# A change to a kernel

A Trainium2 kernel in raw Bass. Each change is traced through the code before it is run; then its result is given, and at the end why.

## The inputs

From the reference program:

~~~python
kernel_name = 'mk_vit_tower_d2_tok_img256_r4_cf2a62'
~~~

The reference program's inputs, by name, type and shape:

~~~text
x: float32 [4, 64, 64, 64]
L0_tok_qkv_w: float32 [192, 64]
L0_tok_qkv_b: float32 [192]
L0_tok_proj_w: float32 [64, 64]
L0_tok_proj_b: float32 [64]
L0_attn_W_qkv: float32 [192, 64]
L0_attn_W_proj: float32 [64, 64]
L0_attn_b_proj: float32 [64]
L0_attn_temperature: float32 [1]
L0_ffn_route_id: int32 [64]
L0_ffn_Wi: float32 [128, 64]
L0_ffn_bi: float32 [128]
L0_ffn_Wr: float32 [2, 16, 128, 128]
L0_ffn_br: float32 [2, 16, 128]
L0_ffn_Ws: float32 [2, 1, 128, 128]
L0_ffn_bs: float32 [2, 1, 128]
L0_ffn_Wo: float32 [64, 128]
L0_ffn_bo: float32 [64]
L1_attn_Wqkv: float32 [64, 192]
L1_attn_bqkv: float32 [192]
L1_ffn_weight: float32 [1, 8, 64, 64]
L1_ffn_proj_w: float32 [8, 64]
L1_ffn_proj_b: float32 [8]
L1_ffn_scale: float32 [1, 1, 64]
~~~

## The kernel

This version passes the check below. Parts that the changes do not touch are left out, as marked.

~~~python
from contextlib import ExitStack
import numpy as np
import concourse.bass as bass
from concourse import mybir
F32 = mybir.dt.float32
BF16 = mybir.dt.bfloat16
I32 = mybir.dt.int32
ALU = mybir.AluOpType
ACT = mybir.ActivationFunctionType
AX = mybir.AxisListType
P = 128
B, H, W, C = 4, 64, 64, 64
NH, HD = 8, 8
TOK = B * H * W
TILES = TOK // P
WIN = 8
QP = 4
NQ = QP * QP
HALF = 3
KS = QP + 2 * HALF
NKL = KS * KS
NKT = WIN * WIN
NC = W // QP
# ... lines 24 to 26 left out
LEAD = 5
# ... lines 28 to 41 left out
    for first, n in ((3, QP), (7, 3), (0, 3)):
        order += [r * KS + first + k for r in range(KS) for k in range(n)]
    return order
def shape_tables():
# ... lines 46 to 48 left out
    half = HD // 2
    freq = (1.0 / 10000.0 ** (np.arange(0, half, 2, dtype=np.float32) / half)).astype(np.float32)
    _, use, d = head_rows()
# ... lines 52 to 56 left out
    scale = np.where(use < 2, np.float32(HD ** -0.5), np.float32(1.0))[:, None]
    t["cos"] = (cos * scale).astype(np.float32)
    t["sin"] = (sin * scale).astype(np.float32)
    own = (np.arange(P)[:, None] == np.arange(P)[None, :] + 2 * HD) & (use < 2)[None, :]
# ... lines 61 to 67 left out
    keys = np.zeros((2, C, 8, KS, KS), np.float32)
# ... lines 69 to 82 left out
    far = np.abs(np.arange(KS)[:, None] - HALF - np.arange(QP)[None, :]) > HALF
# ... lines 84 to 105 left out
def build(nc, a, out):
    ctx = ExitStack()
    with ctx:
# ... lines 109 to 112 left out
        bank = {n: ctx.enter_context(nc.psum_tensor("ps_" + n, [P, 512], F32)) for n in ("T", "J1", "AV", "OT")}
# ... lines 114 to 119 left out
        q_mask, ones_h = sb("q_mask", [P, NH]), sb("ones_h", [P, 4, 32])
# ... lines 121 to 124 left out
        key_shift, head_row = sb("key_shift", [P, P]), sb("head_row", [P, 2])
# ... lines 126 to 146 left out
        q_block, v_patch = tile_a, tile_b[0:NKL, :, :].rearrange("k a (p c) -> k a p c", c=C)
        key_st, key_patch, key_rows = sb("key_st", [P, 2, KS * W + 8]), sb("key_patch", [P, 2, 8 * NKL]), sb("key_rows", [P, 2, 8 * NKL])
        q_st = sb("q_st", [P, 2, P])
# ... lines 150 to 191 left out
        def times(count, most=None):
            if isinstance(count, int):
                return max(min(count, most) if most else count, 0) + 1
            return count + 1
# ... lines 196 to 198 left out
        T1 = named("tok", "x_in0", "x_in1", "qk_ps", "rope_mul", "rope", "k_ps", "k_sb", "v_ps", "v_sb", "max_ps", "max_done", "top_ps", "top_sb",
                   "scores", "exp_done", "av_done", "rec_done", "attn_out", "proj", "h_done")
        T2 = named("loc", "q_in0", "q_in1", "k_in0", "k_in1", "edge_in0", "edge_in1", "v_in0", "v_in1", "q_block", "k_patch", "max_ps", "max_done", "maxT", "negmax",
                   "scores", "exp_done", "sums", "av_done", "rec_done", "picked", "attn_out", "proj", "h_done")
# ... lines 203 to 209 left out
        def credited(count):
            return count + 1 + CREDIT
        s_tok = [bank["S0"], bank["S1"], bank["J2"], bank["MX"]]
        k_tok = [tile_a[:, par, :].rearrange("k (w n) -> k w n", w=WIN) for par in range(2)]
# ... lines 214 to 254 left out
        def pairs(eng, part, end=1):
# ... lines 256 to 267 left out
        NT = TOK // 512
        NS = TOK // 256
        def value_rows(i, group):
            first, n = ((0, QP), (1, 3), (NC - 1, 3))[group]
            src = v_d[bass.ds(i * (QP * W) + GUARD + first, NC), :]
            return bass.AP(src.tensor, src.offset, [[W * C, KS], [NC * C, n], [1, NC * C]])
        def value_keys(par, group):
            at, n = ((0, QP), (QP * KS, 3), (7 * KS, 3))[group]
            return v_patch[at:at + KS * n, par, :, :].rearrange("k a c -> k (a c)")
        block = ctx.enter_context(nc.Block())
        @block.sync
        def _(sp):
            loads = [(ident[:, :], a["ident"]), (cos[:, :], a["cos"]), (sin[:, :], a["sin"]), (w_qk[:, :], a["w_qk"]),
                     (b_qk[:, :], a["b_qk"]), (w_v1[:, :], a["w_v1"]), (w_p1[:, :], a["w_p1"]), (w_p1_rows[:, :, :], a["w_p1_rows"]),
                     (b_v1[:, :], a["b_v1"]), (top_rows[:, :, :], a["top_rows"]), (key_shift[:, :], a["key_shift"]), (head_row[:, :], a["head_row"])]
            later = [(q_mask[:, :], a["q_mask"]), (ones_h[:, :, :], a["ones_h"]), (q_rows[:, :], a["q_rows"]), (m_sb[:, :], a["m_init"]),
                     (decay[:, :], a["decay"]), (decay_q[:, :], a["decay_q"]), (key_rows[:, 0, :], a["key_rows"]),
                     (key_rows[:, 1, :], a["key_rows"]), (decay_k[:, :], a["decay_k"]), (w_kq2[:, :], a["w_kq2"]), (w_v2[:, :], a["w_v2"]),
                     (w_p2[:, :], a["w_p2"]), (head_mask[:, :], a["head_mask"]), (bias2[:, :], a["b_p2"].broadcast_to((P, C))), (temp[:, :], a["temp"].broadcast_to((P, 1))),
                     (w_i[:, :], a["w_i"]), (b_i[:, :], a["b_i"]), (shared[:, :, :], a["shared"]), (w_o[:, :], a["w_o"]),
                     (b_o[:, :], a["b_o"].broadcast_to((P, C))), (w_qT[:, :], a["w_qT"]), (w_kT[:, :], a["w_kT"]), (w_v3[:, :], a["w_v3"]),
                     (w_gate[:, :], a["w_gate"]), (b_gate[:, :], a["b_gate"]), (lane_mask[:, :], a["lane_mask"]), (spread_f[:, :], a["spread"]),
                     (lane_sum_f[:, :], a["lane_sum"]), (half_sum_f[:, :], a["half_sum"]), (scale_bc[:, :], a["scale"].broadcast_to((P, C))), (route_i[:, :], a["route"]), (keep[:, :, :], a["keep"]),
                     (experts[:, :, 0:NEXP, :], a["experts"])]
            assert len(loads) == NFIRST and len(later) == NLATER
            def x_in(i, par):
                sp.wait_ge(T1["v_ps"], times(i - 1))
                sp.dma_start(xT[:, par, :], a["x"][bass.ds(i, 1), :, :].rearrange("a r n -> (a r) n")).then_inc(T1["x_in%d" % par], 16)
# ... lines 296 to 300 left out
            for n, (dst, src) in enumerate(later):
# ... lines 302 to 304 left out
            with sp.Fori(2, NT // 2) as j:
# ... lines 306 to 311 left out
            def store_rows(m, par):
                at = bass.ds(m * (QP * W) + EDGES, QP * W)
                sp.wait_ge(L["k_sb"], times(m + 1))
# ... lines 315 to 318 left out
                sp.dma_start(q_d[bass.ds(m, 1), :, :].rearrange("t (x c) n -> c (t x) n", c=C),
                             q_sb[C:P, par, :].rearrange("c (a n) -> c a n", n=P)).then_inc(L["stored%d" % par], 16)
                sp.wait_ge(L["v_sb"], times(m + 1))
                settle(sp)
                sp.dma_start(v_d[at, :].rearrange("(p t) c -> p (t c)", t=2), v_sb[:, par, :, :].rearrange("p t c -> p (t c)")).then_inc(L["stored%d" % par], 16)
            def stored(pair, par):
# ... lines 325 to 334 stand in the diff
            def edge_in(i, par):
                sp.wait_ge(T2["scores"], credited((i - 1) * 2))
                settle(sp)
                sp.dma_start(key_rows[EDGE[0]:C + EDGE[1] + 1, par, :], a["edge"][bass.ds(i, 1), :, :].rearrange("a x n -> (a x) n")).then_inc(T2["edge_in%d" % par], 16)
# ... lines 339 to 346 left out
            def strip(j, par):
                i = j * 2 + par
                flat = isinstance(i, int)
                edge_in(i, par)
                if not flat or i + 2 < NS:
                    stored(j + 1, par)
                if not flat or i + 1 < NS:
                    keys_in(i + 1, 1 - par)
                if not flat or i + 3 < NS:
# ... lines 356 to 359 left out
            def weights_in(i):
                sp.wait_ge(FF["hid_sb"], times(i * 3))
                settle(sp)
                e = sp.value_load(route_x[0:1, bass.ds(i, 1)], min_val=0, max_val=NEXP)
                sp.dma_start(w_exp[:, :, :], experts[:, :, bass.ds(e, 1), :].rearrange("p l a n -> p l (a n)")).then_inc(FF["w_in"], 16)
            def store(i):
                sp.wait_ge(BN["y"], times(i + 1))
                settle(sp)
                sp.dma_start(o_v[:, bass.ds(i * 2, 2), :], yo[:, :, :]).then_inc(BN["stored"], 16)
            def spread_in(g, par):
                sp.wait_ge(BN["xg"], times(g + 1))
                sp.wait_ge(BN["w_ps"], times((g - 1) * 8))
                for part in range(3):
                    for n in range(4):
                        sp.dma_start(x_parts[par][32 * part:32 * (part + 1), 1024 * n:1024 * (n + 1)], xg[32 * n:32 * (n + 1), :]).then_inc(BN["x_in"], 16)
            def strips(j, par):
                if not isinstance(j, int) or j < NS:
# ... lines 377 to 382 left out
            sp.wait_ge(T2["h_done"], times(NS))
            sp.dma_start(w_bin, a["w_bin"]).then_inc(s_gate_w, 16)
            staggered(sp, strips)
            sp.wait_ge(BN["stored"], times(16 * NS))
        @block.gpsimd
        def _(gp):
# ... lines 389 to 397 left out
            for n, (dst, value) in enumerate(fills):
# ... lines 399 to 402 left out
            def tok_turned(i, par):
                gp.wait_ge(T1["rope_mul"], times((i + 1) * 2))
                gp.wait_ge(T1["scores"], times(i - 1))
# ... lines 406 to 410 left out
            gp.tensor_tensor(shared[:, :, 0:HID], shared[:, :, 0:HID],
                             ident[:, :].rearrange("p (a n) -> p a n", a=1).broadcast_to((P, NLAY, P)), ALU.add).then_inc(s_shared, 1)
            gp.wait_ge(s_shared, 1)
            for l in range(NLAY):
                tok_turned(4 + l, l % 2)
                if l:
                    gp.wait_ge(s_prep, l)
                gp.tensor_tensor(experts[:, l, :, :], experts[:, l, :, :],
                                 shared[:, l, :].rearrange("p (a n) -> p a n", a=1).broadcast_to((P, NEXP + 1, HID + 1)), ALU.add).then_inc(s_prep, 1)
            with gp.Fori(3, NT // 2) as j:
# ... lines 421 to 430 stand in the diff
                gp.wait_ge(q["veps"], times(i + 1))
                gp.tensor_tensor(rstd[:, :], veps[:, :], minus_half[:, 0:veps.shape[1]], ALU.pow).then_inc(q["rstd"], 1)
            def pre_std(m):
                gp.wait_ge(L["xn"], times(m * 2))
# ... lines 435 to 439 left out
                gp.tensor_tensor(shift[:, :], minus_mean[:, :], rstd[:, :], ALU.mult).then_inc(L["shift"], 1)
            def norm_and_bias(m):
                pre_std(m)
                bias_rows(m)
            def bias_rows(m):
                gp.wait_ge(L["xn"], times((m + 1) * 2))
# ... lines 446 to 479 stand in the diff
            gp.wait_ge(T2["h_done"], times(NS))
            gp.memset(tile_a[PARTS:P, :, :], 0.0).then_inc(s_clear, 1)
            gp.wait_ge(s_clear, 1)
            gp.memset(tile_b[PARTS:P, :, :], 0.0).then_inc(s_clear, 1)
            gp.wait_ge(s_clear, 2)
            def strips(j, par):
# ... lines 486 to 488 left out
                if e is not None:
# ... lines 490 to 492 left out
                    gp.tensor_tensor(h[:, bass.ds(e * 2, 2), :], h[:, bass.ds(e * 2, 2), :],
                                     b_o[:, :].rearrange("p (a c) -> p a c", a=1).broadcast_to((P, 2, C)), ALU.add).then_inc(FF["biased"], 1)
# ... lines 495 to 498 left out
        def _(pe):
            pe.sem_inc(T2["scores"], CREDIT)
# ... lines 501 to 508 left out
            def tok_qk(i, pair, par):
                pe.wait_ge(T1["x_in%d" % par], times((pair + 1) * 16))
                pe.wait_ge(T1["rope_mul"], times(i * 2))
                pe.wait_ge(T1["k_sb"], times(i * 4))
                settle(pe)
                pe.matmul(bank["T"][:, :], w_qk[0:C, :], xT[0:C, par, :], start=True, stop=True)
                pe.matmul(bank["J1"][:, :], w_qk[C:P, :], xT[C:P, par, :], start=True, stop=True).then_inc(T1["qk_ps"], 1)
            def tok_keys(i, par):
                pe.wait_ge(T1["rope"], times(i + 1))
                settle(pe)
                for half, name in enumerate(("T", "J1")):
                    at = slice(256 * half, 256 * (half + 1))
                    pe.matmul(bank[name][:, at], key_shift[:, :], rot[:, par, at], start=True, stop=True).then_inc(T1["k_ps"], 1)
            def tok_v(i, par):
                pe.wait_ge(T1["v_sb"], times(i * 4))
                pe.wait_ge(T1["h_done"], times(i - 2))
                settle(pe)
                for p in range(4):
                    for ab in range(2):
                        for e in range(2):
                            at = 256 + (p * 2 + ab) * 32
                            mm = pe.matmul(bank["OT"][rows_of(e), at:at + 32], xT[rows_of(e), par, window(ab, p)], w_v1[rows_of(e), 32 * e:32 * (e + 1)],
                                           start=True, stop=True)
                mm.then_inc(T1["v_ps"], 1)
            def tok_max(i, par, g):
                pe.wait_ge(T1["k_sb"], times((i + 1) * 4))
                pe.wait_ge(T1["exp_done"], times((i - 1) * 4 + 2 * g + 2))
                settle(pe)
                for p in range(4):
                    for ab in range(2):
                        for j in (2 * g, 2 * g + 1):
                            r = slice(32 * j, 32 * (j + 1))
                            mm = pe.matmul(s_tok[j][C * ab:C * (ab + 1), p * P:(p + 1) * P],
                                           top_half(rot[r, par, window(ab, p)]),
                                           top_half(k_tok[par][r, 4 * ab + p, :]),
# ... lines 544 to 549 left out
            def tok_scores(i, par):
                pe.wait_ge(T1["top_sb"], times(i + 1))
                settle(pe)
                for p in range(4):
                    for j in range(4):
                        r = slice(32 * j, 32 * (j + 1))
                        pe.matmul(s_tok[j][:, p * P:(p + 1) * P], top_half(top_rows[r, p, :]), top1_T[r, :], start=True, stop=False)
                    for ab in range(2):
                        at = slice((p * 2 + ab) * NKT, (p * 2 + ab + 1) * NKT)
                        for j in range(4):
                            r = slice(32 * j, 32 * (j + 1))
                            mm = pe.matmul(s_tok[j][:, at], k_tok[par][r, 4 * ab + p, :], rot[r, par, window(ab, p)], start=False, stop=ab == 1)
                mm.then_inc(T1["scores"], 1)
            def tok_values(i, par):
# ... lines 564 to 571 left out
                for p in range(4):
                    for ab in range(2):
                        for j in range(4):
                            at = slice((p * 2 + ab) * NKT, (p * 2 + ab + 1) * NKT)
                            mm = pe.matmul(bank["AV"][32 * j:32 * (j + 1), p * NKT:(p + 1) * NKT], v_tok[par][:, p, ab, j, :], prob1[:, j, at],
                                           start=ab == 0, stop=ab == 1)
                mm.then_inc(T1["av_done"], 1)
            def tok_project(i):
                pe.wait_ge(T1["attn_out"], times(i + 1))
                pe.wait_ge(T1["v_sb"], times((min(i + 3, NT) if isinstance(i, int) else i + 3) * 4))
                pe.wait_ge(T1["h_done"], times(i))
                settle(pe)
                for y in range(4):
                    for y2 in range(2):
                        for ab in range(2):
                            at = 32 * (2 * y2 + ab)
                            mm = pe.matmul(bank["OT"][at:at + 32, y * C:(y + 1) * C], aT1[:, 32 * (2 * y + y2):32 * (2 * y + y2 + 1)],
                                           w_p1_rows[:, ab, :], start=True, stop=True)
                mm.then_inc(T1["proj"], 1)
            def tok(j, par):
                i = j * 2 + par
# ... lines 593 to 610 stand in the diff
            tok_v(0, 0)
            tok_max(0, 0, 0)
# ... lines 613 to 618 stand in the diff
            def pre_turn(m):
                pe.wait_ge(L["xn"], times((m + 1) * 2))
                pe.wait_ge(L["xT_sb"], times(m))
                settle(pe)
                for t in range(2):
                    mm = pe.transpose(bank["T"][0:C, 256 + t * P:256 + (t + 1) * P], xn[:, t, :], ident[:, :])
                mm.then_inc(L["xT_ps"], 1)
            def pre_values(m, par):
                pe.wait_ge(L["xT_sb"], times(m + 1))
                pe.wait_ge(L["v_sb"], times(m))
                settle(pe)
                for t in range(2):
                    mm = pe.matmul(bank["OT"][:, 256 + t * C:256 + (t + 1) * C], xnp[:, par, :].rearrange("c (n t) -> c t n", t=2)[:, t, :], w_v2[:, :], start=True, stop=True)
                mm.then_inc(L["v_ps"], 1)
            def pre_keys(m, par, added):
                pe.wait_ge(L["k_sb"], times(m))
                pe.wait_ge(L["q_sb"], times(m))
                pe.wait_ge(T2["h_done"], times(added))
                settle(pe)
# ... lines 638 to 646 stand in the diff
                n = 4 * NKL
                for x in range(2):
                    pe.matmul(m_loc[x][:, 0:n], top_half(q_rows[rows_of(x), :]), top_half(key_rows[rows_of(x), par, g * n:(g + 1) * n]), start=True, stop=False)
                for u in range(4):
                    for x in range(2):
                        at = 4 * g + u
                        mm = pe.matmul(m_loc[x][:, u * NKL:(u + 1) * NKL], top_half(q_block[rows_of(x), par, at * P:(at + 1) * P]),
                                       top_half(key_patch[rows_of(x), par, at * NKL:(at + 1) * NKL]), start=False, stop=u == 3)
                mm.then_inc(T2["max_ps"], 1)
            def turn_maxima(i, turned):
# ... lines 657 to 659 left out
                pe.transpose(bank["T"][:, 0:P], m_sb[:, :], ident[:, :]).then_inc(T2["maxT"], 1)
            def scores(j, par, g):
                i = j * 2 + par
                if g == 0:
                    pe.wait_ge(T2["negmax"], times(i + 1))
                pe.wait_ge(T2["exp_done"], times(i * 4 + 2 * g))
                settle(pe)
                for u in range(4):
                    for x in range(2):
                        at = 4 * g + u
                        pe.matmul(s_loc[x][0:NKL, u * P:(u + 1) * P], top_half(key_rows[rows_of(x), par, at * NKL:(at + 1) * NKL]), mT[rows_of(x), par, :],
                                  start=True, stop=False)
                    for x in range(2):
                        at = 4 * g + u
                        mm = pe.matmul(s_loc[x][0:NKL, u * P:(u + 1) * P], key_patch[rows_of(x), par, at * NKL:(at + 1) * NKL],
                                       q_block[rows_of(x), par, at * P:(at + 1) * P], start=False, stop=True)
                mm.then_inc(T2["scores"], 1)
            def values(j, par, g):
# ... lines 678 to 684 left out
                sums = bank["OT"][:, 0:P].rearrange("m (r p c) -> m p r c", r=QP, c=QP)
                attn = bank["AV"][:, :].rearrange("m (a r p c) -> m p a r c", a=4, r=QP, c=QP)
                for hd in range(4):
                    for x in range(2):
                        for e in range(2):
                            m = slice(32 * (2 * x + e), 32 * (2 * x + e + 1))
                            at = prob1[0:NKL, 2 * g + x, :].rearrange("k (p h r c) -> k h p r c", p=4, h=NH, r=QP)[:, 4 * e + hd, :, :, :]
# ... lines 692 to 694 left out
                for u in range(4):
                    for x in range(2):
                        for e in range(2):
                            m = slice(32 * (2 * x + e), 32 * (2 * x + e + 1))
                            at = prob1[0:NKL, 2 * g + x, u * P + C * e:u * P + C * (e + 1)].rearrange("k (a r c) -> k a r c", a=4, r=QP)
                            mm = pe.matmul(attn[m, 4 * g + u, :, :, :], v_patch[:, par, 8 * x + 4 * g + u, 32 * e:32 * (e + 1)], at, start=True, stop=True)
                mm.then_inc(T2["av_done"], 1)
            def project(i, taken):
                pe.wait_ge(L["k_sb"], times(taken))
                pe.wait_ge(L["q_sb"], times(taken))
                pe.wait_ge(T2["attn_out"], times(i + 1))
                pe.wait_ge(T2["h_done"], times(i))
                settle(pe)
                for t in range(2):
                    for r in (2 * t, 2 * t + 1):
                        for x in range(2):
                            at = C * (r % 2) + 32 * x
                            mm = pe.matmul(bank["J1"][at:at + 32, t * C:(t + 1) * C], aT1[rows_of(x), 32 * r:32 * (r + 1)], w_p2[rows_of(x), :], start=True, stop=True)
                mm.then_inc(T2["proj"], 1)
            def front():
                for m in range(LEAD):
                    pre_turn(m)
                    pre_values(m, m % 2)
# ... lines 718 to 720 left out
                turn_maxima(0, LEAD)
            def strip(j, par):
                i = j * 2 + par
                m = ahead(j, par)
                first, last = isinstance(i, int) and i == 0, isinstance(i, int) and i == NS - 1
                scores(j, par, 0)
                if not last:
# ... lines 728 to 738 stand in the diff
                if m is not None:
                    pre_keys(m, 1 - par, i)
                if not last:
                    turn_maxima(i + 1, made(j, par))
                values(j, par, 1)
            strips_ahead(pe, front, strip)
            project(NS - 1, NS)
            pe.matmul(bank["AV"][:, C:C + P], w_qT[:, :], w_kT[:, :], start=True, stop=True).then_inc(s_qk, 1)
            def strips(j, par):
                f, r, g, n, q, p = (inside(j - k) for k in (1, 2, 4, 5, 6, 7))
                turns = min(max(j, 0), NSTRIP + 3) if isinstance(j, int) else j
                def weights(k, half, d):
                    settle(pe)
                    for oh in range(2):
                        for a in range(2):
                            at = (2 * (k % 2) + a) * 4 + k // 2
                            mm = pe.matmul(d[:, a * 512 + oh * 256:a * 512 + (oh + 1) * 256], w_parts[:, at, oh, :, :].rearrange("r i o -> r (i o)"),
                                           x_parts[half][:, at * 256:(at + 1) * 256], start=True, stop=True)
# ... lines 757 to 762 left out
                def reduce(q, pair):
                    if pair == 0:
                        signed(q, 0)
                    signed(q, 2 * pair + 1)
                    settle(pe)
                    for k in (2 * pair, 2 * pair + 1):
# ... lines 769 to 772 left out
                if q is not None:
                    if isinstance(q, int) and q == 0:
# ... lines 775 to 780 left out
                if f is not None or g is not None:
# ... lines 782 to 790 left out
                    for t in range(2):
                        mm = pe.transpose(bank["T"][:, t * P:(t + 1) * P], xn_fg[:, t, :], ident[:, :])
# ... lines 793 to 799 left out
                if f is not None or g is not None:
# ... lines 801 to 806 left out
                    if f is not None:
                        pe.matmul(bank["J1"][:, 0:256], w_i[0:C, :], xfgT[0:C, :], start=True, stop=True).then_inc(FF["hid_ps"], 1)
                    if g is not None:
                        pe.matmul(bank["T"][:, 0:256], w_gate[C:P, :], xfgT[C:P, :], start=True, stop=True).then_inc(BN["g_ps"], 1)
# ... lines 811 to 820 left out
                if f is not None:
# ... lines 822 to 824 left out
                    pe.matmul(bank["J1"][:, 0:256], w_exp[:, 0, 0:HID], hidT[:, 0, :], start=True, stop=True).then_inc(FF["hid_ps"], 1)
# ... lines 826 to 851 left out
                if f is not None:
                    pe.wait_ge(FF["hid_sb"], times(f * 3 + 2))
                    settle(pe)
                    pe.matmul(bank["J1"][:, 0:256], w_exp[:, 1, 0:HID], hidT[:, 1, :], start=True, stop=True).then_inc(FF["hid_ps"], 1)
                if g is not None:
# ... lines 857 to 859 left out
                    if isinstance(g, int) and g == 0:
# ... lines 861 to 879 left out
                if f is not None:
                    pe.wait_ge(FF["hid_sb"], times(f * 3 + 3))
                    settle(pe)
                    for t in range(2):
                        mm = pe.matmul(bank["J1"][:, t * C:(t + 1) * C], hidT[:, 2, t * P:(t + 1) * P], w_o[:, :], start=True, stop=True)
# ... lines 885 to 897 left out
                if n is not None:
                    if isinstance(n, int) and n == 0:
# ... lines 900 to 908 left out
        def _(act):
# ... lines 910 to 912 left out
            def tok_v(i, par):
                act.wait_ge(T1["v_ps"], times(i + 1))
                act.wait_ge(T1["av_done"], times(i - 1))
                for ab in range(2):
                    for e in range(2):
# ... lines 918 to 923 stand in the diff
                act.wait_ge(T1["top_ps"], times(i + 1))
# ... lines 925 to 935 stand in the diff
            act.wait_ge(s_const, NCONST)
            def pre_norm(m):
                _, mv, _, rstd = ln_sb["pre"]
                act.wait_ge(L["shift"], times(m + 1))
                act.wait_ge(L["xT_ps"], times(m))
                settle(act)
                for t in range(2):
                    act.activation(xn[:, t, :], h[:, bass.ds(m * 2 + t, 1), :].rearrange("p a c -> p (a c)"), ACT.Identity,
                                   bias=shift[:, t:t + 1], scale=rstd[:, t:t + 1]).then_inc(L["xn"], 1)
            def pre_turned(m, par):
                act.wait_ge(L["xT_ps"], times(m + 1))
                act.wait_ge(L["kq_ps"], times(m - 1))
                act.activation(xnp[0:C, par, :].rearrange("c (r b q) -> c r b q", r=QP, b=QP),
                               bank["T"][0:C, 256:512].rearrange("c (r q b) -> c r b q", r=QP, b=QP), ACT.Copy).then_inc(L["xT_sb"], 1)
            def pre_values(m, pair, par):
                act.wait_ge(L["v_ps"], times(m + 1))
                act.wait_ge(L["stored%d" % par], times(pair * 48))
                act.activation(v_sb[:, par, :, :], bank["OT"][:, 256:384].rearrange("p (t c) -> p t c", t=2), ACT.Copy).then_inc(L["v_sb"], 1)
            def pre_keys(m, pair, par):
                act.wait_ge(L["kq_ps"], times(m + 1))
                act.wait_ge(L["stored%d" % par], times(pair * 48))
                act.activation(kpad[:, par, :], bank["J1"][0:C, 256:512], ACT.Copy).then_inc(L["k_sb"], 1)
            def neg_max(i, par):
                act.wait_ge(T2["maxT"], times(i + 1))
                act.activation(mT[:, par, :], bank["T"][:, 0:P], ACT.Copy, scale=-1.0).then_inc(T2["negmax"], 1)
            def front():
                act.wait_ge(T1["h_done"], times(NT))
                pre_norm(0)
                for m in range(LEAD):
                    pre_turned(m, m % 2)
                    pre_norm(m + 1)
                    pre_values(m, m // 2, m % 2)
                    pre_keys(m, m // 2, m % 2)
                neg_max(0, 0)
                act.wait_ge(T1["av_done"], times(NT))
# ... lines 971 to 975 left out
            def values_in(i, par, group):
                act.wait_ge(T2["av_done"], credited((i - 1) * 2))
                settle(act)
                act.dma_start(value_keys(par, group), value_rows(i, group)).then_inc(T2["v_in%d" % par], 16)
            def strip(j, par):
                i = j * 2 + par
                m = ahead(j, par)
                more = not isinstance(i, int) or i + 1 < NS
                nxt = made(j, par)
                nxt = nxt if not isinstance(nxt, int) or nxt < NS else None
                def weights(g):
                    act.wait_ge(T2["scores"], credited(i * 2 + g + 1))
                    act.wait_ge(T2["av_done"], credited((i - 1) * 2 + g + 1))
# ... lines 989 to 993 left out
                if not isinstance(i, int) or i + 2 < NS:
# ... lines 995 to 1010 left out
            def strips(j, par):
# ... lines 1012 to 1022 left out
                if f is not None or g is not None:
                    act.wait_ge(FF["xT_ps"], times(j))
                    act.activation(xfgT[:, :], bank["T"][:, 0:256], ACT.Copy).then_inc(FF["xT_sb"], 1)
                if g is not None:
                    act.wait_ge(BN["x_ps"], times(g))
                    act.activation(xs[:, :], bank["T"][:, 0:256], ACT.Sign).then_inc(BN["xs"], 1)
                if q is not None:
                    sign(2)
                if f is not None:
                    act.wait_ge(FF["hid_ps"], times(f * 3 + 1))
                    act.activation(hidT[:, 0, :], bank["J1"][:, 0:256], ACT.Relu, bias=b_i[:, 0:1]).then_inc(FF["hid_sb"], 1)
# ... lines 1034 to 1038 left out
                if f is not None:
                    act.wait_ge(FF["hid_ps"], times(f * 3 + 2))
                    act.activation(hidT[:, 1, :], bank["J1"][:, 0:256], ACT.Relu, bias=w_exp[:, 0, HID:HID + 1]).then_inc(FF["hid_sb"], 1)
# ... lines 1042 to 1048 left out
                if f is not None:
                    act.wait_ge(FF["hid_ps"], times(f * 3 + 3))
                    act.activation(hidT[:, 2, :], bank["J1"][:, 0:256], ACT.Relu, bias=w_exp[:, 1, HID:HID + 1]).then_inc(FF["hid_sb"], 1)
# ... lines 1052 to 1056 left out
        def _(dve):
# ... lines 1058 to 1068 left out
            def normalize(name, q, i, src, dst, turned, count):
# ... lines 1070 to 1072 left out
                for t in range(mv.shape[1]):
                    s = src(t)
                    d = dst(t)
                    if len(d.shape) == 3:
                        s = s.rearrange("p (a c) -> p a c", a=1).broadcast_to((P, 2, C))
                    dve.tensor_scalar(d, s, mv[:, t, 0:1], rstd[:, t:t + 1], ALU.subtract, ALU.mult).then_inc(q["xn"], 1)
            def rows(t0, n):
                return h[:, bass.ds(t0, n), :]
            def row(t0):
                return lambda t: h[:, bass.ds(t0 + t, 1), :].rearrange("p a c -> p (a c)")
# ... lines 1083 to 1087 left out
            def routes():
# ... lines 1089 to 1093 left out
                dve.scalar_tensor_tensor(out=route_ok[:, :], in0=route_i[:, :], scalar=float(NEXP), in1=route_ok[:, :], op0=ALU.is_lt, op1=ALU.mult).then_inc(s_route, 1)
                dve.wait_ge(s_route, 2)
                dve.scalar_tensor_tensor(out=route_f[:, :], in0=route_i[:, :], scalar=-float(NEXP), in1=route_ok[:, :], op0=ALU.add, op1=ALU.mult).then_inc(s_parts, 1)
                dve.wait_ge(s_parts, 2)
                dve.tensor_scalar(route_x[:, :], route_f[:, :], float(NEXP), None, ALU.add).then_inc(s_route, 1)
            def tok_rope(i, par):
                dve.wait_ge(T1["qk_ps"], times(i + 1))
# ... lines 1101 to 1114 stand in the diff
                dve.tensor_tensor(rows(i * 4, 4), bank["OT"][:, 0:256].rearrange("p (t c) -> p t c", t=4),
                                  bias1[:, :].rearrange("p (a c) -> p a c", a=1).broadcast_to((P, 4, C)), ALU.add).then_inc(T1["h_done"], 1)
            def tok_normalize(i):
                dve.wait_ge(T1["av_done"], times(i + 1))
                dve.reciprocal(rec1[:, :], bank["AV"][:, 256:512]).then_inc(T1["rec_done"], 1)
                dve.wait_ge(T1["rec_done"], times(i + 1))
                dve.wait_ge(T1["proj"], times(i))
                dve.tensor_tensor(aT1[:, 0:256].rearrange("r (y p x) -> r p y x", y=WIN, p=4),
                                  bank["AV"][:, 0:256].rearrange("r (p y x) -> r p y x", p=4, y=WIN),
                                  rec1[:, :].rearrange("r (p y x) -> r p y x", p=4, y=WIN), ALU.mult).then_inc(T1["attn_out"], 1)
            def tok_max(i):
                dve.wait_ge(T1["top_ps"], times(i))
                for j in range(4):
                    dve.wait_ge(T1["max_ps"], times(i * 2 + j // 2 + 1))
                    dve.tensor_reduce(top1[:, j, 0:NH], s_tok[j][:, :].rearrange("q (w k) -> q w k", k=NKT), AX.X, ALU.max).then_inc(T1["max_done"], 1)
            def tok(j, par):
                i = j * 2 + par
# ... lines 1132 to 1151 stand in the diff
                dve.wait_ge(L["shift"], times(m))
                moments("pre", L, m, row(m * 2))
                dve.tensor_scalar(minus_mean[:, :], ln_sb["pre"][1][:, :, 0], -1.0, None, ALU.mult).then_inc(L["minus_mean"], 1)
            def pre_queries(m, pair, par):
                dve.wait_ge(L["kq_ps"], times(m + 1))
                dve.wait_ge(L["stored%d" % par], times(pair * 48))
                dve.tensor_scalar(q_sb[C:P, par, :].rearrange("c (p r w) -> c p r w", p=16, r=QP),
                                  bank["J1"][C:P, 256:512].rearrange("c (r w p) -> c p r w", p=16, r=QP),
                                  temp[C:P, :], float(HD ** -0.5), ALU.mult, ALU.mult).then_inc(L["q_sb"], 1)
# ... lines 1161 to 1166 left out
            def weigh(i):
                dve.wait_ge(T2["sums"], times(i + 1))
                dve.reciprocal(rec2[:, :], bank["OT"][:, 0:P]).then_inc(T2["rec_done"], 1)
                dve.wait_ge(T2["av_done"], credited((i + 1) * 2))
                dve.wait_ge(T2["proj"], times(i))
                settle(dve)
                for hd in range(4):
                    src, own = bank["AV"][:, hd * P:(hd + 1) * P], head_mask[:, hd:hd + 1]
                    if hd == 0:
                        dve.tensor_scalar(aT1[:, 0:P], src, own, None, ALU.mult).then_inc(T2["picked"], 1)
                    else:
                        dve.wait_ge(T2["picked"], times(i * 4 + hd))
                        settle(dve)
                        dve.scalar_tensor_tensor(out=aT1[:, 0:P], in0=src, scalar=own, in1=aT1[:, 0:P], op0=ALU.mult, op1=ALU.add).then_inc(T2["picked"], 1)
                dve.wait_ge(T2["rec_done"], times(i + 1))
                dve.wait_ge(T2["picked"], times(i * 4 + 4))
                settle(dve)
                dve.tensor_tensor(aT1[:, 0:P], aT1[:, 0:P], rec2[:, :], ALU.mult).then_inc(T2["attn_out"], 1)
            def residual(i):
                dve.wait_ge(L["biased"], times(i + 1))
                dve.wait_ge(T2["proj"], times(i + 1))
                dve.tensor_tensor(rows(i * 2, 2), bank["J1"][:, 0:128].rearrange("p (t c) -> p t c", t=2), rows(i * 2, 2), ALU.add).then_inc(T2["h_done"], 1)
            def front():
                pre_moments(0)
                pre_moments(1)
                for m in range(LEAD):
                    if m + 2 <= LEAD:
                        pre_moments(m + 2)
# ... lines 1195 to 1197 left out
            def strip(j, par):
                i = j * 2 + par
                m = ahead(j, par)
                nxt = made(j, par)
                more = not isinstance(nxt, int) or nxt < NS
# ... lines 1203 to 1212 stand in the diff
                    pre_queries(m, j + 2 + par, 1 - par)
                weigh(i)
            strips_ahead(dve, front, strip)
            residual(NS - 1)
            dve.wait_ge(T2["h_done"], times(NS))
            def add_rows(i, ps, q):
                dve.tensor_tensor(rows(i * 2, 2), bank[ps][:, 0:128].rearrange("p (t c) -> p t c", t=2), rows(i * 2, 2), ALU.add).then_inc(q["h_done"], 1)
            def gate_weights(j):
                if j == 0:
                    dve.tensor_copy(spread[:, :], spread_f[:, :]).then_inc(s_placed, 1)
                    dve.tensor_copy(lane_sum[:, 0, :], lane_sum_f[:, :]).then_inc(s_placed, 1)
                    dve.tensor_scalar(lane_sum[:, 1, :], lane_sum_f[:, :], 1.0 / TINY, None, ALU.mult).then_inc(s_placed, 1)
# ... lines 1225 to 1241 left out
                if j in (3, 4):
                    for lane in (2 * j - 6, 2 * j - 5):
                        dve.tensor_scalar(w_parts[0:PARTS, :, :, lane, :], w_sel.rearrange("p (n h o) -> p n h o", n=16, h=2),
                                          lane_mask[0:PARTS, lane:lane + 1], None, ALU.mult).then_inc(s_placed, 1)
            def strips(j, par):
                e, f, r, b, g, q, p = (inside(j - k) for k in (0, 1, 2, 3, 4, 6, 7))
                turns = min(max(j, 0), NSTRIP + 3) if isinstance(j, int) else j
# ... lines 1249 to 1252 left out
                if r is not None:
# ... lines 1254 to 1256 left out
                    dve.tensor_scalar(kd3[:, 0, 0:C + 1], xn_r[:, 0, 0:C + 1], decay_k[:, :], None, ALU.mult).then_inc(RT["kd"], 1)
                    dve.tensor_scalar(kd3[:, 1, 0:C + 1], xn_r[:, 1, 0:C + 1], decay_k[:, :], keep[:, 0, bass.ds(r, 1)], ALU.mult, ALU.mult).then_inc(RT["kd"], 1)
# ... lines 1259 to 1261 left out
                if g is not None:
                    dve.wait_ge(BN["g_ps"], times(g + 1))
                    dve.wait_ge(BN["xg"], times(g))
                    dve.tensor_scalar(gates[:, :], bank["T"][:, 0:256], b_gate[:, 0:1], 0.0, ALU.add, ALU.is_gt).then_inc(BN["gates"], 1)
# ... lines 1266 to 1271 left out
                if r is not None:
                    dve.wait_ge(RT["uv_ps"], times(r + 1))
                    dve.tensor_tensor(ud3[:, :], bank["OT"][:, 0:256], decay_q[:, :], ALU.mult).then_inc(RT["ud"], 1)
                if p is not None:
                    dve.wait_ge(BN["y_ps"], times(p + 1))
                    dve.wait_ge(BN["y"], times(p))
                    dve.tensor_tensor(ys[:, :, :], bank["T"][:, 256:256 + 2 * C].rearrange("p (t c) -> p t c", t=2),
                                      scale_bc[:, :].rearrange("p (a c) -> p a c", a=1).broadcast_to((P, 2, C)), ALU.mult).then_inc(BN["ys"], 1)
# ... lines 1280 to 1283 left out
                if g is not None:
# ... lines 1285 to 1287 left out
                    dve.tensor_tensor(xg[:, :].rearrange("r (n t) -> r n t", n=4), ring(5, par)[:, :].rearrange("r (n t) -> r n t", n=4),
                                      gates[:, :].rearrange("r (a t) -> r a t", a=1).broadcast_to((P, 4, 256)), ALU.mult).then_inc(BN["xg"], 1)
# ... lines 1290 to 1293 left out
                if r is not None:
                    dve.wait_ge(RT["s_ps"], times(r + 1))
                    dve.wait_ge(RT["state"], times(r * 2))
                    dve.scalar_tensor_tensor(out=state[:, 2 * par + 1, :], in0=state[:, 2 * par, :], scalar=float(ALPHA ** P),
                                             in1=bank["OT"][:, 384:384 + C], op0=ALU.mult, op1=ALU.add).then_inc(RT["state"], 1)
                    dve.tensor_tensor(sd3[:, :, :], bank["OT"][:, 0:256].rearrange("p (t n) -> p t n", t=2),
                                      decay[:, :].rearrange("p (a n) -> p a n", a=1).broadcast_to((P, 2, P)), ALU.mult).then_inc(RT["sd"], 1)
                    dve.wait_ge(RT["state"], times(r * 2 + 1))
                    settle(dve)
                    dve.scalar_tensor_tensor(out=state[:, (2 * par + 2) % 4, :], in0=state[:, 2 * par + 1, :], scalar=keep[:, 1, bass.ds(r, 1)],
                                             in1=bank["OT"][:, 384 + C:512], op0=ALU.mult, op1=ALU.add).then_inc(RT["state"], 1)
                if f is not None:
# ... lines 1306 to 1308 left out
                    dve.tensor_tensor(rows(f * 2, 2), bank["J1"][:, 0:128].rearrange("p (t c) -> p t c", t=2), rows(f * 2, 2), ALU.add).then_inc(FF["h_done"], 1)
# ... lines 1310 to 1329 left out
    j, use, d = head_rows()
# ... lines 1331 to 1369 left out
~~~

## The check

Each version is built for the chip and then run in the instruction-level simulator with its race detector on. The run must end, and the outputs must be finite and agree with the reference within bounds. A version can fail by a data race, a semaphore race, a deadlock, NaN or inf, wrong values, a read of memory that it has not written, or a refusal by the build. The simulator fills memory that was never written with NaN and refuses most reads of bytes that still belong to an earlier tile. The race detector takes semaphore waits and drains, with what follows from them, as order. Queue order serves between TensorE's matmuls and transposes, except in the row-tile case below; on another engine it does not order a compute instruction's write after an earlier compute instruction's read, whatever the distance. It also counts as data races, when nothing orders them, two engines on one PSUM bank and 32-partition quadrant, reads included; two matmuls from different row tiles of one tiling mode into one bank and quadrant; and two Pool instructions in which different Q7 cores both read or both write the same 16 partitions, the cores being counted from each operand's start partition. A wait on an engine's compute instruction covers its earlier compute instructions. Most reads of SBUF or PSUM bytes last written under another tensor's name are refused, padding included.

## Change 1, to the kernel above

~~~diff
--- before.py
+++ after.py
@@ -325,10 +325,10 @@
                 sp.wait_ge(L["stored%d" % par], times((pair + 1) * 48))
                 settle(sp)
             def keys_in(i, par):
-                sp.wait_ge(T2["q_block"], times(i - 1))
+                sp.wait_ge(T2["q_block"], times((i - 1) * 2))
                 settle(sp)
                 sp.dma_start(q_st[:, par, :], q_d[bass.ds(i, 1), :, :].rearrange("a r n -> (a r) n")).then_inc(T2["q_in%d" % par], 16)
-                sp.wait_ge(T2["k_patch"], times((i - 1) * 2))
+                sp.wait_ge(T2["k_patch"], times((i - 1) * 4))
                 settle(sp)
                 for x in range(2):
                     sp.dma_start(key_st[rows_of(x), par, :], k_d[:, bass.ds(i * (QP * W) + GUARD - 8 + 8 * x, KS * W + 8)]).then_inc(T2["k_in%d" % par], 16)
@@ -421,10 +421,10 @@
                 tok_turned(j * 2, 0)
                 tok_turned(j * 2 + 1, 1)
             gp.wait_ge(s_prep, NLAY)
-            def patches(buf):
+            def patches(buf, part):
                 v = buf
-                near = bass.AP(v.tensor, v.offset + 8, [list(v.ap[0]), [1, 8], [NC, QP * KS]])
-                far = bass.AP(v.tensor, v.offset + 9, [list(v.ap[0]), [1, 8], [NC - 2, 2], [W, KS], [NC, 3]])
+                near = bass.AP(v.tensor, v.offset + 8 + 4 * part, [list(v.ap[0]), [1, 4], [NC, QP * KS]])
+                far = bass.AP(v.tensor, v.offset + 9 + 4 * part, [list(v.ap[0]), [1, 4], [NC - 2, 2], [W, KS], [NC, 3]])
                 return near, far
             def inv_std(name, q, i):
                 _, _, veps, rstd = ln_sb[name]
@@ -446,34 +446,38 @@
                 settle(gp)
                 gp.tensor_tensor(h[:, bass.ds(m * 2, 2), :], h[:, bass.ds(m * 2, 2), :],
                                  bias2[:, :].rearrange("p (a c) -> p a c", a=1).broadcast_to((P, 2, C)), ALU.add).then_inc(L["biased"], 1)
-            def strip_patches(i, pair, par):
+            def strip_patches(i, pair, par, part):
+                own = slice(4 * part, 4 * (part + 1))
                 gp.wait_ge(T2["q_in%d" % par], times((pair + 1) * 16))
-                gp.wait_ge(T2["scores"], credited((i - 1) * 2))
+                gp.wait_ge(T2["scores"], credited((i - 1) * 2 - 1 + part))
                 settle(gp)
-                gp.tensor_tensor(q_block[:, par, :].rearrange("c (p h q) -> c p h q", h=NH, q=NQ),
-                                 q_st[:, par, :].rearrange("c (p a q) -> c p a q", a=1, q=NQ).broadcast_to((P, 8, NH, NQ)),
-                                 q_mask[:, :].rearrange("c (a h e) -> c a h e", a=1, e=1).broadcast_to((P, 8, NH, NQ)),
+                gp.tensor_tensor(q_block[:, par, :].rearrange("c (p h q) -> c p h q", h=NH, q=NQ)[:, own, :, :],
+                                 q_st[:, par, :].rearrange("c (p a q) -> c p a q", a=1, q=NQ)[:, own, :, :].broadcast_to((P, 4, NH, NQ)),
+                                 q_mask[:, :].rearrange("c (a h e) -> c a h e", a=1, e=1).broadcast_to((P, 4, NH, NQ)),
                                  ALU.mult).then_inc(T2["q_block"], 1)
                 gp.wait_ge(T2["k_in%d" % par], times((pair + 1) * 32))
                 settle(gp)
-                keys = key_patch[:, par, :].rearrange("c (p n) -> c p n", p=8)
-                near, far = patches(key_st[:, par, :])
+                keys = key_patch[:, par, :].rearrange("c (p n) -> c p n", p=8)[:, own, :]
+                near, far = patches(key_st[:, par, :], part)
                 gp.tensor_copy(keys[:, :, 0:QP * KS], near).then_inc(T2["k_patch"], 1)
                 gp.tensor_copy(keys[:, :, QP * KS:NKL].rearrange("c p (b r w) -> c p b r w", b=2, r=KS), far).then_inc(T2["k_patch"], 1)
             def front():
                 for m in range(LEAD + 1):
                     norm_and_bias(m)
                 gp.wait_ge(T1["scores"], times(NT))
-                strip_patches(0, 0, 0)
-                strip_patches(1, 0, 1)
+                for i in range(2):
+                    strip_patches(i, 0, i, 0)
+                    strip_patches(i, 0, i, 1)
             def strip(j, par):
                 i = j * 2 + par
                 m = made(j, par)
                 nxt = not isinstance(i, int) or i + 2 < NS
+                if nxt:
+                    strip_patches(i + 2, j + 1, par, 0)
                 if not isinstance(m, int) or m < NS:
                     pre_std(m)
                 if nxt:
-                    strip_patches(i + 2, j + 1, par)
+                    strip_patches(i + 2, j + 1, par, 1)
                 if not isinstance(m, int) or m < NS:
                     bias_rows(m)
             strips_ahead(gp, front, strip)
@@ -593,18 +597,17 @@
                 last = isinstance(i, int)
                 more = not last or i + 1 < NT
                 tok_top(i)
-                if more:
-                    tok_v(i + 1, 1 - par)
-                tok_scores(i, par)
+                if not last or i > 1:
+                    tok_project(i - 2)
                 if more:
                     tok_keys(i + 1, 1 - par)
-                if not last or i:
-                    tok_project(i - 1)
+                tok_scores(i, par)
+                if not last or i + 2 < NT:
+                    tok_qk(i + 2, j + 1, par)
                 if more:
                     tok_max(i + 1, 1 - par, 0)
+                    tok_v(i + 1, 1 - par)
                     tok_max(i + 1, 1 - par, 1)
-                if not last or i + 2 < NT:
-                    tok_qk(i + 2, j + 1, par)
                 tok_values(i, par)
             tok_qk(0, 0, 0)
             tok_keys(0, 0)
@@ -613,6 +616,7 @@
             tok_max(0, 0, 1)
             tok_qk(1, 0, 1)
             pairs(pe, tok)
+            tok_project(NT - 2)
             tok_project(NT - 1)
             pe.wait_ge(s_later, 16 * NLATER)
             pe.wait_ge(s_const, NCONST)
@@ -638,9 +642,9 @@
                 pe.matmul(bank["J1"][:, 256:512], w_kq2[:, :], xnp[:, par, :], start=True, stop=True).then_inc(L["kq_ps"], 1)
             def peak(j, par, g):
                 i = j * 2 + par
+                pe.wait_ge(T2["q_block"], times(i * 2 + g + 1))
+                pe.wait_ge(T2["k_patch"], times(i * 4 + 2 * g + 2))
                 if g == 0:
-                    pe.wait_ge(T2["q_block"], times(i + 1))
-                    pe.wait_ge(T2["k_patch"], times((i + 1) * 2))
                     pe.wait_ge(T2["edge_in%d" % par], times((j + 1) * 16))
                 pe.wait_ge(T2["max_done"], times(i * 4 + 2 * g))
                 settle(pe)
@@ -728,11 +732,11 @@
                     peak(*after(j, par), 0)
                 if m is not None:
                     pre_turn(m)
-                if not first:
-                    project(i - 1, min(i + LEAD, NS) if isinstance(i, int) else i + LEAD)
                 if m is not None:
                     pre_values(m, 1 - par)
                 scores(j, par, 1)
+                if not first:
+                    project(i - 1, min(i + LEAD, NS) if isinstance(i, int) else i + LEAD)
                 if not last:
                     peak(*after(j, par), 1)
                 values(j, par, 0)
@@ -918,6 +922,14 @@
                         at = HD * (2 * e + ab)
                         act.activation(v_tok[par][rows_of(e), :, ab, :, at:at + HD],
                                        bank["OT"][rows_of(e), 256:512].rearrange("k (p s h d) -> k p s h d", p=4, s=2, d=HD)[:, :, ab, :, :], ACT.Copy).then_inc(T1["v_sb"], 1)
+            def tok_keys(i, par):
+                act.wait_ge(T1["scores"], times(i - 1))
+                for half, name in enumerate(("T", "J1")):
+                    act.wait_ge(T1["k_ps"], times(i * 2 + half + 1))
+                    for e in range(2):
+                        act.activation(k_tok[par][:, 4 * half:4 * (half + 1), NKT * e:NKT * (e + 1)],
+                                       bank[name][:, 256 * half:256 * (half + 1)].rearrange("r (w k) -> r w k", w=4),
+                                       ACT.Identity, scale=head_row[:, e:e + 1]).then_inc(T1["k_sb"], 1)
             def tok(j, par):
                 i = j * 2 + par
                 last = isinstance(i, int)
@@ -925,11 +937,14 @@
                 act.activation(top1_T[:, :], s_tok[3][:, 0:P], ACT.Copy, scale=-1.0).then_inc(T1["top_sb"], 1)
                 more = not last or i + 1 < NT
                 if more:
-                    tok_v(i + 1, 1 - par)
+                    tok_keys(i + 1, 1 - par)
                 act.wait_ge(T1["av_done"], times(i))
                 act.wait_ge(T1["scores"], times(i + 1))
                 for n in range(4):
                     act.activation(prob1[:, n, :], s_tok[n][:, :], ACT.Exp).then_inc(T1["exp_done"], 1)
+                if more:
+                    tok_v(i + 1, 1 - par)
+            tok_keys(0, 0)
             tok_v(0, 0)
             pairs(act, tok)
             act.wait_ge(s_later, 16 * NLATER)
@@ -1101,14 +1116,6 @@
                 dve.wait_ge(T1["rope"], times(i))
                 dve.scalar_tensor_tensor(out=t_cos[:, :], in0=bank["T"][:, :], scalar=b_qk[:, 0:1], in1=cos[:, :], op0=ALU.add, op1=ALU.mult).then_inc(T1["rope_mul"], 1)
                 dve.scalar_tensor_tensor(out=t_sin[:, :], in0=bank["J1"][:, :], scalar=b_qk[:, 1:2], in1=sin[:, :], op0=ALU.add, op1=ALU.mult).then_inc(T1["rope_mul"], 1)
-            def tok_keys(i, par):
-                dve.wait_ge(T1["scores"], times(i - 1))
-                for half, name in enumerate(("T", "J1")):
-                    dve.wait_ge(T1["k_ps"], times(i * 2 + half + 1))
-                    for e in range(2):
-                        dve.tensor_scalar(k_tok[par][:, 4 * half:4 * (half + 1), NKT * e:NKT * (e + 1)],
-                                          bank[name][:, 256 * half:256 * (half + 1)].rearrange("r (w k) -> r w k", w=4),
-                                          head_row[:, e:e + 1], None, ALU.mult).then_inc(T1["k_sb"], 1)
             def tok_rows(i):
                 dve.wait_ge(T1["proj"], times(i + 1))
                 settle(dve)
@@ -1132,20 +1139,18 @@
                 last = isinstance(i, int)
                 if not last or i:
                     tok_normalize(i - 1)
-                if not last or i + 1 < NT:
-                    tok_keys(i + 1, 1 - par)
-                if not last or i:
-                    tok_rows(i - 1)
+                if not last or i > 1:
+                    tok_rows(i - 2)
+                if not last or i + 2 < NT:
+                    tok_rope(i + 2, par)
                 if not last or i + 1 < NT:
                     tok_max(i + 1)
-                if not last or i + 2 < NT:
-                    tok_rope(i + 2, par)
             tok_rope(0, 0)
-            tok_keys(0, 0)
             tok_max(0)
             tok_rope(1, 1)
             pairs(dve, tok)
             tok_normalize(NT - 1)
+            tok_rows(NT - 2)
             tok_rows(NT - 1)
             routes()
             def pre_moments(m):
@@ -1203,10 +1208,10 @@
                 first, last = isinstance(i, int) and i == 0, isinstance(i, int) and i == NS - 1
                 if not last:
                     maxima(i + 1, 0)
+                if more:
+                    pre_moments(nxt)
                 if not first:
                     residual(i - 1)
-                if more:
-                    pre_moments(nxt)
                 if not last:
                     maxima(i + 1, 1)
                 if m is not None:
~~~

### Trace

1. Hunks in order.
- sp `keys_in`: thresholds on `q_block` and `k_patch` double.
- gp `patches`: gains `part`, with 4 of 8 patch positions and offset `+4*part`.
- gp `strip_patches`: split in halves over `q_block`, `key_patch`, `q_st`, `key_st`. Its `scores` wait becomes `(i - 1) * 2 - 1 + part`. `strip` is reordered.
- PE `tok`: project lags by two, keys precede scores, qk moves up, v falls between the two max halves. Banks T, J1, OT.
- PE tail: `tok_project(NT - 2)` added.
- PE `peak`: waits per half.
- PE local `strip`: `project(i - 1)` moves behind `pre_values` and `scores(j, par, 1)`. Banks J1, OT.
- ACT: takes `tok_keys` (T, J1 into `k_tok`). `tok_v` moves after the exps.
- DVE: loses `tok_keys`, rows lag by two, rope moves before max. In the local strip `pre_moments` moves before `residual`.

2. `keys_in(i)` reuses `q_st[par]` and `key_st[par]`, last read by patches of strip i-2. After strips 0..i-2 the counts are 2(i-1) for `q_block` and 4(i-1) for `k_patch`. For i=2 that is 2 and 4. The new thresholds equal these.

3. `patches`: part 1 starts near at `offset + 12` and far at `offset + 13`, 4 steps of 1. These are positions 4..7 of the old 8-step pattern. The far destination is 100-40 = 60 = 2*10*3. The q operands are all (P, 4, 8, 16). Shapes agree.

4. Is q_block half 0 overwritten early? `scores(i-2, g)` reads `at = 4 * g + u`. Scores of strip i-2 bring the count to 2i-3 after g=0 and 2i-2 after g=1. The wait is 2i-3+part, so each half is released exactly. Earlier `peak` reads are covered by the same wait. At i=0 the argument is -3, giving CREDIT-2. The value of CREDIT is left out, so nothing is concluded from it.

5. `peak(i, g)`: half g needs `q_block` 2i+g+1 and `k_patch` 4i+2g+2. The front emits (0,0), (0,1), (1,0), (1,1), so the counts are 1,2,3,4 and 2,4,6,8. The thresholds match.

6. Can Pool's new order deadlock? At strip i, `strip_patches(i + 2, ..., 0)` needs `scores(i,0)`, already ahead on PE, and `keys_in(i+2)` from sp strip i+1. That load waits on patches of strip i and on `stored` rows i+3, produced strips earlier with a lead of five. The body under `i + 3 < NS` in sp's strip is left out. The printed lines show no cycle.

7. Token stage on T and J1. `tok_keys(i+1)` on PE waits `rope` i+2, after DVE's `rope_mul`. ACT reads after `k_ps`. `tok_qk(i+2)` waits `k_sb` 4(i+2), which is ACT's copy of keys(i+1). ACT's write of `k_tok` waits `scores` times(i), so scores(i-1), the last reader of that parity, is done. PE signals `k_ps` before `tok_scores(i)`, and ACT needs only scores(i-1), so there is no cycle. The Identity operands are [128,4,64] with a [128,1] scale, within what ACTIVATE takes.

8. Token stage on OT. At PE trip i, `tok_project(i-2)` waits `v_sb` 4(i+1), so v(i) is copied, and `h_done` i-2. `tok_v(i+1)` waits `h_done` i-1, so DVE's rows(i-2) read is over. For i=2 these are project(0), `v_sb` 12, `h_done` 0, then v(3) with `h_done` 1. DVE's rows(i-2) needs proj i-1, issued earlier in that PE trip.
Tail: project(NT-2) needs rows(NT-3) from the last trip. normalize(NT-1) needs proj NT-1. project(NT-1) needs rows(NT-2) and attn_out NT. All are reachable.

9. `aT1` and DVE order in tokens: normalize(i-1) waits `proj` i-1, which is project(i-2), the last reader. rope(i+2) waits qk(i+2), issued before `tok_max(i+1)`. `tok_values(i)` has its waits left out, but ACT's v(i) precedes exp(i) on its queue in any case.

10. Local J1: `project(i-1, i+5)` waits `k_sb` and `q_sb` for pre_keys 0..i+4, and `pre_keys(i+5)` waits `h_done` i, which is residual(i-1). DVE's residual(i-1) follows `pre_moments(i+6)`, which touches other rows of h. That is ordered.

11. Which wait travelled with the moved `project`? It contains `pe.wait_ge(T2["attn_out"], times(i + 1))`. Called with i-1, that makes PE wait for the end of DVE's `weigh(i-1)`. Before the change it stood ahead of `pre_values(m, 1 - par)`, which writes `bank["OT"][:, 256 + t * C:...]`. `weigh(i-1)` reads the same bank: `dve.reciprocal(rec2[:, :], bank["OT"][:, 0:P])`. The columns differ, but bank and all four quadrants coincide.

12. Does another wait order them? Take i=1. `weigh(0)` reads OT after `sums` 1, whose matmuls belong to PE strip 0's values. The exact increment line is left out, but the g=1 half of the sums is in `values(0, 1)`, PE's last call of strip 0. PE strip 1 then issues the following.
- `scores(1, 0)`: waits `negmax` (ACT) and `exp_done` (ACT).
- `peak(2, 0)`: waits Pool's patches, the edge load and `max_done` times(8), which is `maxima(1, 1)`, in DVE strip 0 before `weigh(0)`.
- `pre_turn(6)`: waits `xn` and `xT_sb`. xn(6) stems from shift(6) and `pre_moments(6)`, also in DVE strip 0 before `weigh(0)`.
- `pre_values(6)`: waits `xT_sb` times(7) and `v_sb` times(6), both ACT. Printed `pre_turned` waits only `xT_ps` and `kq_ps`.
None covers the reciprocal of `weigh(0)`. The first waits that would are `attn_out` in `project(0)` and `max_done` 10 in `peak(2, 1)`, both now later.

13. Could Pool or ACT carry it indirectly? Pool's printed strip waits are on inputs, `scores`, `xn` and `veps`. ACT's printed local waits include `scores`, `av_done`, `xT_ps`, `shift`, `v_ps`, `kq_ps`, `maxT` and `stored`. Behind `stored`, q_sb up to q_sb(5) comes from `pre_queries` no later than DVE strip 0, still before `weigh(0)`. The bodies at 989 to 1010 are left out, but no printed line awaits `rec_done` or `attn_out` there. The Trainium skill's PSUM page says a TensorE write and a VectorE read of one bank and quadrant collide whatever the columns, and are to be guarded by semaphore.

14. Weighing: the halved patches, renumbered counts and token reorder hold. The fault is the OT pair, `pre_values(i+5)` on PE against the reciprocal of `weigh(i-1)` on DVE, from strip 1 on. It is a missing order, so the race detector should report it whatever the timing. Deadlock through left-out lines is a distant second. The forecast is a data race in the form of a PSUM bank conflict.

Verdict before the run: it fails with a data race (chance of passing: 10 in 100).

### Result

The version failed with a data race.

~~~text
PsumBankConflict: PSUM bank conflict (core 0): PE WRITE(ps_OT) and the earlier DVE READ(ps_OT) both use PSUM bank 3, partitions 0-31, and nothing orders them: the earlier instruction is DVE instruction #351 and engine PE is only synchronized with DVE instructions through #349.
Prior Instruction I-8071 : DVE Reciprocal wait:S[loc_sums]>=2 out=[dt.float32@rec2_set:[[128, 128], [1, 128]]] in=[dt.float32@ps_OT_set:[[512, 128], [1, 128]]]  update:S[loc_rec_done]++1
Current Instruction I-3102 :  PE Matmult out=[dt.float32@ps_OT_set+256:[[512, 128], [1, 64]]] in=[dt.float32@w_v2_set:[[64, 128], [1, 64]], dt.float32@xnp_set:[[512, 128], [2, 128]]] start_tensor_calc=True stop_tensor_calc=True tile_size=(128, 128) tile_position=(0, 0) 
~~~

## Trying a fix

Steps 11 and 12 found it: DVE #351, waiting `loc_sums` at 2, is the reciprocal of `weigh(0)`, PE's I-3102 is `pre_values` at `ps_OT_set+256`, and PE knows DVE only through #349. A `rec_done` wait must precede that write, leaving `project` in its new place.

~~~diff
--- before.py
+++ after.py
@@ -734,4 +734,5 @@
                     pre_turn(m)
                 if m is not None:
+                    pe.wait_ge(T2["rec_done"], times(i))
                     pre_values(m, 1 - par)
                 scores(j, par, 1)
~~~

The i-th reciprocal belongs to `weigh(i-1)`, so `times(i)` orders exactly the OT read before `pre_values(i+5)`; at i=0 it asks only for the starting value 1. The sums it needs were issued in PE's strip i-1, and DVE reaches them without work from behind this wait, so no deadlock shows. The remaining risk is a second fault behind the first, likely in the later local strips or in left-out waits of `values`. Passing is more likely than not. Chance of passing: 84 in 100.

The patched version passed the check.

The run confirms that PE write and DVE read of OT are now ordered and that nothing further fails in the check; the patched version was not run on a chip. The patch cures the fault. It gives up the overlap of `pre_values` with the reciprocal of `weigh(i-1)`, while the rest of `weigh(i-1)` may still overlap. The moved `project` stays. No hunk was tested alone.

## Why change 1 failed

The rule is in the message and in the Trainium skill's PSUM page: two engines on one bank and quadrant must be ordered, whatever the columns. Before the change, the `attn_out` wait in `project(i - 1, ...)` stood ahead of `pre_values` and protected it. By that page an overlap on the chip raises `PSUM_COLLISION` and mostly corrupts the read, so a chip would be harmed whenever the two overlap in time (not run).

The trace in hindsight. The forecast of a data race was right, and steps 11 and 12 decided it; both hold. Steps 4, 6, 9, 12 and 13 touched left-out lines: CREDIT, sp's strip, the waits of `tok_values`, the increment of `sums`, and ACT's strip body. The message settles the doubt of step 13, since no hidden path orders the pair. The deadlock called distant in step 14 has no support: the patched version passed with only one wait added.

To carry over. When a call that carries waits is moved later on an engine's queue, list every access that its waits ordered for the calls it used to precede, and check that another wait still orders each. In PSUM, check by bank and quadrant, not by column.
